# Expert weight loading in smaller transfers, and a rearranged slot loop on the tensor engine with weight offsets and load counts fetched one slot ahead

A Trainium2 kernel in raw Bass, reviewed for correctness before it was run.

## The reference

~~~python
import numpy as np
import jax
import jax.numpy as jnp
def _softmax(x, axis=-1):
    return jax.nn.softmax(x, axis=axis)
def _gelu(x):
    return jax.nn.gelu(x, approximate=True)
def _silu(x):
    return jax.nn.silu(x)
def _sigmoid(x):
    return jax.nn.sigmoid(x)
def _layernorm(x, axis=-1, eps=1e-05):
    m = jnp.mean(x, axis=axis, keepdims=True)
    v = jnp.var(x, axis=axis, keepdims=True)
    return (x - m) / jnp.sqrt(v + eps)
def _scatter_add(tgt, idx, src, axis=0):
    return tgt.at[idx].add(src)
def _segment_sum(src, seg, n):
    return jax.ops.segment_sum(src, seg, n)
kernel_name = 'mk_adaln_d1_jaxref_r8_64adff'
def setup_inputs(seed: int=0):
    np.random.seed(seed)
    _w = jnp.asarray
    def _L0_attn_setup():
        import jax, jax.numpy as jnp
        import numpy as np
        BATCH, SEQ, D_MODEL, D_STATE = (4, 512, 256, 128)
        key = jax.random.key(seed)
        kx, kb, kc = jax.random.split(key, 3)
        x = jax.random.normal(kx, (BATCH, SEQ, D_MODEL), dtype=jnp.float32)
        B = jax.random.normal(kb, (D_STATE, D_MODEL), dtype=jnp.float32) * 0.01
        C = jax.random.normal(kc, (D_MODEL, D_STATE), dtype=jnp.float32) * 0.01
        D = jnp.zeros((D_MODEL,), dtype=jnp.float32)
        return {'x': x, 'B': B, 'C': C, 'D': D}
    _L0_attn_in = _L0_attn_setup()
    def _L0_ffn_setup():
        import jax, jax.numpy as jnp
        import numpy as np
        B, S, H, I, E = (2, 64, 256, 512, 8)
        JITTER_EPS = 0.01
        NEG_INF = float('-inf')
        def _route(logits):
            max1 = jnp.max(logits, axis=-1, keepdims=True)
            ind1 = jnp.argmax(logits, axis=-1, keepdims=True)
            factor1 = jnp.maximum(jnp.abs(logits), max1)
            mask1 = (max1 - logits) / factor1 > 2.0 * JITTER_EPS
            gates1 = jax.nn.softmax(jnp.where(mask1, NEG_INF, logits), axis=-1)
            mult1 = jnp.take_along_axis(gates1, ind1, axis=-1)
            sel1_onehot = jax.nn.one_hot(ind1[..., 0], E, dtype=jnp.bool_)
            masked_scores = jnp.where(sel1_onehot, NEG_INF, logits)
            max2 = jnp.max(masked_scores, axis=-1, keepdims=True)
            ind2 = jnp.argmax(masked_scores, axis=-1, keepdims=True)
            factor2 = jnp.maximum(jnp.abs(logits), max2)
            mask2 = (max2 - masked_scores) / factor2 > 2.0 * JITTER_EPS
            gates2 = jax.nn.softmax(jnp.where(mask2, NEG_INF, masked_scores), axis=-1)
            mult2 = jnp.take_along_axis(gates2, ind2, axis=-1)
            return (jnp.concatenate([mult1, mult2], axis=-1), jnp.concatenate([ind1, ind2], axis=-1))
        key = jax.random.key(seed)
        ks = jax.random.split(key, 5)
        std = 0.02
        return {'hidden_states': jax.random.normal(ks[0], (B, S, H), jnp.float32), 'gate_w': jax.random.normal(ks[1], (E, H), jnp.float32) * std, 'w1': jax.random.normal(ks[2], (E, I, H), jnp.float32) * std, 'w2': jax.random.normal(ks[3], (E, H, I), jnp.float32) * std, 'w3': jax.random.normal(ks[4], (E, I, H), jnp.float32) * std}
    _L0_ffn_in = _L0_ffn_setup()
    _L0_c = _w((lambda *s: np.random.randn(*s).astype(np.float32) * 0.05)(4, 256))
    _L0_wmod = _w((lambda *s: np.random.randn(*s).astype(np.float32) * 0.05)(256, 6 * 256) * 256 ** (-0.5))
    _d = {'L0_attn_x': _L0_attn_in['x'], 'L0_attn_B': _L0_attn_in['B'], 'L0_attn_C': _L0_attn_in['C'], 'L0_attn_D': _L0_attn_in['D'], 'L0_ffn_gate_w': _L0_ffn_in['gate_w'], 'L0_ffn_w1': _L0_ffn_in['w1'], 'L0_ffn_w2': _L0_ffn_in['w2'], 'L0_ffn_w3': _L0_ffn_in['w3'], 'L0_c': _L0_c, 'L0_wmod': _L0_wmod}
    _x0 = _d['L0_attn_x']
    _d['L0_attn_x'] = jax.random.normal(jax.random.fold_in(jax.random.key(seed), 1), (4, 512, 256), dtype=_x0.dtype)
    del _x0
    return _d
def reference(L0_attn_x, L0_attn_B, L0_attn_C, L0_attn_D, L0_ffn_gate_w, L0_ffn_w1, L0_ffn_w2, L0_ffn_w3, L0_c, L0_wmod):
    def _L0_attn_ref(x, B, C, D):
        import jax, jax.numpy as jnp
        import numpy as np
        BATCH, SEQ, D_MODEL, D_STATE = (4, 512, 256, 128)
        state = jnp.tanh(jnp.einsum('bsd,nd->bsn', x, B))
        return jnp.einsum('bsn,dn->bsd', state, C) + D * x
    def _L0_ffn_ref(hidden_states, gate_w, w1, w2, w3):
        import jax, jax.numpy as jnp
        import numpy as np
        B, S, H, I, E = (2, 64, 256, 512, 8)
        JITTER_EPS = 0.01
        NEG_INF = float('-inf')
        def _route(logits):
            max1 = jnp.max(logits, axis=-1, keepdims=True)
            ind1 = jnp.argmax(logits, axis=-1, keepdims=True)
            factor1 = jnp.maximum(jnp.abs(logits), max1)
            mask1 = (max1 - logits) / factor1 > 2.0 * JITTER_EPS
            gates1 = jax.nn.softmax(jnp.where(mask1, NEG_INF, logits), axis=-1)
            mult1 = jnp.take_along_axis(gates1, ind1, axis=-1)
            sel1_onehot = jax.nn.one_hot(ind1[..., 0], E, dtype=jnp.bool_)
            masked_scores = jnp.where(sel1_onehot, NEG_INF, logits)
            max2 = jnp.max(masked_scores, axis=-1, keepdims=True)
            ind2 = jnp.argmax(masked_scores, axis=-1, keepdims=True)
            factor2 = jnp.maximum(jnp.abs(logits), max2)
            mask2 = (max2 - masked_scores) / factor2 > 2.0 * JITTER_EPS
            gates2 = jax.nn.softmax(jnp.where(mask2, NEG_INF, masked_scores), axis=-1)
            mult2 = jnp.take_along_axis(gates2, ind2, axis=-1)
            return (jnp.concatenate([mult1, mult2], axis=-1), jnp.concatenate([ind1, ind2], axis=-1))
        b, s, h = hidden_states.shape
        x = hidden_states.reshape(-1, h)
        logits = x @ gate_w.T
        mult, sel = _route(logits)
        combine = jnp.einsum('tk,tke->te', mult, jax.nn.one_hot(sel, E, dtype=x.dtype))
        h1 = jnp.einsum('th,eih->eti', x, w1)
        h3 = jnp.einsum('th,eih->eti', x, w3)
        act = jax.nn.silu(h1) * h3
        y = jnp.einsum('eti,ehi->eth', act, w2)
        out = jnp.einsum('eth,te->th', y, combine)
        return out.reshape(b, s, h)
    x = L0_attn_x
    mod = (_silu(L0_c) @ L0_wmod).reshape(L0_c.shape[0], 6, 1, -1)
    sa, ca, ga, sb, cb, gb = (mod[:, 0], mod[:, 1], mod[:, 2], mod[:, 3], mod[:, 4], mod[:, 5])
    ga = (2 * (ga >= 0) - 1) * jnp.maximum(jnp.abs(ga), 0.25)
    gb = (2 * (gb >= 0) - 1) * jnp.maximum(jnp.abs(gb), 0.25)
    h = _layernorm(x, axis=-1) * (1 + ca) + sa
    x = x + ga * _L0_attn_ref(h, L0_attn_B, L0_attn_C, L0_attn_D)
    h = _layernorm(x, axis=-1) * (1 + cb) + sb
    x = x + gb * _L0_ffn_ref(h, L0_ffn_gate_w, L0_ffn_w1, L0_ffn_w2, L0_ffn_w3)
    return x
_drawn_inputs = setup_inputs
def setup_inputs(seed=0):
    import zlib
    import numpy as np
    out = dict(_drawn_inputs(seed))
    spreads = {'L0_attn_D': (0.0, 0.33)}
    factors = {'L0_attn_B': 8.0,
     'L0_attn_C': 8.0,
     'L0_ffn_gate_w': 7.78,
     'L0_ffn_w1': 6.834,
     'L0_ffn_w2': 6.755,
     'L0_ffn_w3': 6.755}
    for name, (base, spread) in spreads.items():
        noise = np.random.default_rng([zlib.crc32(name.encode()), seed]).standard_normal(out[name].shape)
        drawn = base * np.exp(spread * noise) if base else spread * noise
        out[name] = jnp.asarray(drawn.astype(out[name].dtype))
    for name, factor in factors.items():
        out[name] = (out[name] * factor).astype(out[name].dtype)
    return out
~~~

## The kernel before

This version passed the check below.

Parts that the change does not touch are left out, as marked.

~~~python
from contextlib import ExitStack
import concourse.bass as bass
from concourse import mybir
P = 128
BATCH, SEQ, D, NSTATE = 4, 512, 256, 128
E, I, TOPK = 8, 512, 2
TOKENS = BATCH * SEQ
TILES = TOKENS // P
PB = SEQ // P
KD = D // P
KI = I // P
SLOT_TILES = TOKENS * TOPK // P + E - 1
W3 = KD * I
W2 = 2 * W3
WSTEP = W2 + KI * D
MROW = 3 * D
ROWS = 4
EPS = 1e-5
JITTER2 = 0.02
FAR = -3.0e38
F32 = mybir.dt.float32
BF16 = mybir.dt.bfloat16
F16 = mybir.dt.float16
I32 = mybir.dt.int32
U32 = mybir.dt.uint32
ALU = mybir.AluOpType
ACT = mybir.ActivationFunctionType
AX_X = mybir.AxisListType.X
C_ID = 0
C_UP = C_ID + P
C_IOTA = C_UP + P
C_TOK = C_IOTA + P
C_TIE = C_TOK + 2 * TILES
C_TRASH = C_TIE + E
C_END = C_TRASH + 1
def build(nc, x_in, bT_in, c_in, dT_in, gw_in, w_in, cond_in, wmod_in, const_in, out):
    ctx = ExitStack()
    with ctx:
        def sb(name, cols, dt=F32):
            return ctx.enter_context(nc.sbuf_tensor(name, [P, cols], dt))
        def sem(name):
            return ctx.enter_context(nc.semaphore(name))
        h2_dram = nc.dram_tensor("h2_gb_rows", (TOKENS, 2 * D), F32, kind="Internal").ap()
        mod_dram = nc.dram_tensor("mod_rows", (BATCH, 3 * D), F32, kind="Internal").ap()
        w = sb("experts", E * WSTEP)
        x = sb("x", TILES * D)
        wmod = sb("wmod", 2 * KD * MROW)
        const = sb("const", C_END)
        bT = sb("bT", KD * NSTATE)
# ... lines 50 to 54 left out
        WC = KD * BATCH
# ... lines 56 to 82 left out
        R = PB * E
        TE = TILES * E
        NP = TOPK * TILES
# ... lines 86 to 120 left out
        past = sb("past", SLOT_TILES * E)
        expert_f = sb("expert_f", SLOT_TILES)
        expert_off = sb("expert_off", SLOT_TILES, I32)
        load_need = sb("load_need", SLOT_TILES, I32)
        warm_in = sb("warm_in", 512, BF16)
        HV = 3 * SLOT_TILES
# ... lines 127 to 132 left out
        row_to = sb("row_to", SLOT_TILES, U32)
        from_now = sb("from_now", ROWS, U32)
        to_now = sb("to_now", 1, U32)
        rows = [work[:, 2 * n * D:2 * (n + 1) * D] for n in range(ROWS)]
        rest = work[:, 2 * ROWS * D:]
        rowsT = rest[:, 0:KD * P]
        y_gated = rest[:, KD * P:KD * P + D]
# ... lines 140 to 143 left out
        bank = [ctx.enter_context(nc.psum_tensor(f"bank{n}", [P, 512], F32)) for n in range(8)]
# ... lines 145 to 170 left out
        warm_set = sem("warm_up_operand_set")
        w_loaded = sem("expert_weights_loaded")
        consts_set = sem("pool_constants_set")
        mod_stored = sem("mod_rows_stored")
# ... lines 175 to 212 left out
        dve_done = sem("vector_step_done")
        below_ready = sem("distances_ready")
        expo_ready = sem("exponentials_ready")
        rank_ready = sem("ranks_psum_ready")
        count_ready = sem("expert_totals_ready")
        hot_ready = sem("slot_one_hots_ready")
        table_ps_ready = sem("slot_table_psum_ready")
        table_ready = sem("slot_tables_ready")
        idx_ready = sem("row_indices_copied")
        rows_loaded = [sem(f"rows_gathered{n}") for n in range(ROWS)]
        rowsT_ps_ready = sem("rowsT_psum_ready")
        rowsT_ready = sem("rowsT_ready")
        up1_ready = sem("up1_psum_ready")
        up3_ready = sem("up3_psum_ready")
        silu_ready = sem("silu_ready")
        act_ready = sem("act_ready")
        actT_ps_ready = sem("actT_psum_ready")
        actT_ready = sem("actT_ready")
        y_ready = sem("y_psum_ready")
        y_gated_ready = sem("y_gated_ready")
        y_added = sem("y_added_to_output")
        block = ctx.enter_context(nc.Block())
        LAST = SLOT_TILES - 1
        UNROLL = 4
        HEAD = 2 + (LAST - 2) % UNROLL
        assert UNROLL == ROWS and (LAST - HEAD) % UNROLL == 0
        @block.sync
        def _(sp):
            def x_rows(ap, b, n):
                return ap[b * SEQ:(b + n) * SEQ, :].rearrange("(j p) d -> p j d", p=P)
            def tiles(t, b, n):
                return t[:, b * PB * D:(b + n) * PB * D].rearrange("p (j d) -> p j d", d=D)
            def load_expert(e):
                sp.dma_start(w[:, bass.ds(e * WSTEP, WSTEP)], w_in[:, bass.ds(e * WSTEP, WSTEP)]).then_inc(w_loaded, 16)
            half = KD * MROW
            sp.dma_start(cond[:, :], cond_in).then_inc(cond_loaded, 16)
            sp.dma_start(tiles(x, 0, 1), x_rows(x_in, 0, 1)).then_inc(x_first_loaded, 16)
            sp.dma_start(wmod[:, 0:half], wmod_in[:, 0:half]).then_inc(wmod_a_loaded, 16)
            sp.dma_start(const[:, :], const_in).then_inc(const_loaded, 16)
            sp.dma_start(c_nat[:, :], c_in).then_inc(small_loaded, 16)
            sp.dma_start(bT[:, :], bT_in).then_inc(small_loaded, 16)
            sp.dma_start(dT[:, :], dT_in).then_inc(small_loaded, 16)
            sp.dma_start(gw[:, :], gw_in).then_inc(small_loaded, 16)
            sp.dma_start(wmod[:, half:2 * half], wmod_in[:, half:2 * half]).then_inc(wmod_b_loaded, 16)
            sp.dma_start(tiles(x, 1, 1), x_rows(x_in, 1, 1)).then_inc(x_second_loaded, 16)
            sp.dma_start(tiles(x, 2, 2), x_rows(x_in, 2, 2)).then_inc(x_rest_loaded, 16)
            sp.wait_ge(modrow_done, 1)
            sp.dma_start(mod_dram, mod_row[0:BATCH, MROW:2 * MROW]).then_inc(mod_stored, 16)
            sp.wait_ge(mod_stored, 16)
            sp.dma_start(mod_all[:, :], mod_dram.rearrange("(a b) c -> a (b c)", a=1).to_broadcast((P, BATCH * MROW)))\
                .then_inc(mod_spread, 16)
            sp.wait_ge(mod_spread, 16)
            with sp.Fori(0, BATCH) as b:
                sp.dma_start(h2_dram[bass.ds(b * SEQ, SEQ), D:2 * D].rearrange("(j p) d -> p j d", p=P),
                             mod_all[:, bass.ds(b * MROW + 2 * D, D)].unsqueeze(1).to_broadcast((P, PB, D)))\
                    .then_inc(gb_stored, 16)
            load_expert(0)
            with sp.Fori(0, BATCH) as b:
                sp.wait_ge(x1_ready, 2 * b + 2)
                sp.dma_start(out[bass.ds(b * SEQ, SEQ), :].rearrange("(j p) d -> p j d", p=P),
                             x[:, bass.ds(b * (PB * D), PB * D)].rearrange("p (j d) -> p j d", d=D))\
                    .then_inc(x1_stored, 16)
                sp.wait_ge(h2_ready, b + 1)
                sp.dma_start(h2_dram[bass.ds(b * SEQ, SEQ), 0:D].rearrange("(j p) d -> p j d", p=P),
                             h2[:, :].rearrange("p (j d) -> p j d", d=D)).then_inc(h2_stored, 16)
            with sp.Fori(1, E) as e:
                sp.wait_ge(w_loaded, 16 * e)
                load_expert(e)
        @block.gpsimd
        def _(pool):
            pool.memset(warm_in[:, :], 1.0).then_inc(warm_set, 1)
            pool.memset(minus_half[:, :], -0.5).then_inc(consts_set, 1)
            pool.memset(ones_b[:, :], 1.0).then_inc(consts_set, 1)
            for n in range(4):
                pool.memset(scan[n][:, 0:E], 0.0).then_inc(consts_set, 1)
            pool.wait_ge(consts_set, 6)
            def power1(b):
                pool.wait_ge(var_ready, b + 1)
                pool.tensor_tensor(rstd[:, :], var_eps[:, :], minus_half[:, :], ALU.pow).then_inc(rstd_ready, 1)
            def power2(b):
                pool.wait_ge(var2_ready, b + 1)
                pool.tensor_tensor(rstd2[:, :], var_eps2[:, :], minus_half[:, :], ALU.pow).then_inc(rstd2_ready, 1)
                pool.wait_ge(rstd2_ready, b + 1)
                pool.tensor_tensor(shift2[:, :], minus_mean2[:, :], rstd2[:, :], ALU.mult).then_inc(shift2_ready, 1)
            def modulate_h2(b):
                def row(m):
                    return mod_all[:, b * MROW + m * D:b * MROW + (m + 1) * D].unsqueeze(1).to_broadcast((P, PB, D))
                h3 = h2[:, :].rearrange("p (j d) -> p j d", d=D)
                pool.wait_ge(xhat2_ready, PB * (b + 1))
                if b:
                    pool.wait_ge(h2_stored, 16 * b)
                pool.tensor_tensor(h3, xhat2.rearrange("p (j d) -> p j d", d=D), row(1), ALU.mult).then_inc(h2_scaled, 1)
                pool.wait_ge(h2_scaled, b + 1)
                pool.tensor_tensor(h3, h3, row(0), ALU.add).then_inc(h2_ready, 1)
            power1(0)
            power1(1)
            for b in range(BATCH):
                if b + 2 < BATCH:
                    power1(b + 2)
                power2(b)
# ... lines 313 to 315 left out
            copies = pool.alloc_register("index_copies")
            def copy_index(now, table, s, count):
                pool.tensor_copy(now, table[:, bass.ds(s, 1)]).then_inc(idx_ready, 1)
                if count is None:
                    pool.reg_add(copies, copies, 1)
                    count = copies
                pool.wait_ge(gb_stored, 16 * BATCH)
                pool.wait_ge(idx_ready, count)
            def fetch(s, h, count=None):
                copy_index(from_now[:, h:h + 1], row_from, s, count)
                pool.indirect_dma_start(rows[h], None, h2_dram,
                                        bass.IndirectOffsetOnAxis(ap=from_now[:, h:h + 1], axis=0))\
                    .then_inc(rows_loaded[h], 16)
            def add_back(s, count=None):
                pool.wait_ge(y_gated_ready, s + 1)
                copy_index(to_now[:, :], row_to, s, count)
                pool.indirect_dma_start(out, bass.IndirectOffsetOnAxis(ap=to_now[:, :], axis=0), y_gated,
                                        None, compute_op=ALU.add).then_inc(y_added, 16)
            pool.wait_ge(table_ready, 1)
            pool.wait_ge(h2_stored, 16 * BATCH)
# ... lines 336 to 339 left out
            done = 3
            for s in range(1, HEAD):
                fetch(s + 2, (s + 2) % ROWS, done + 1)
                if s >= 2:
                    pool.wait_ge(y_added, 16 * (s - 1))
                add_back(s - 1, done + 2)
                done += 2
            pool.reg_mov(copies, done)
            with pool.Fori(0, (LAST - HEAD) // UNROLL - 1) as r:
                s0 = r * UNROLL + HEAD
                for u in range(UNROLL):
                    fetch(s0 + u + 2, (HEAD + u + 2) % ROWS)
                    pool.wait_ge(y_added, 16 * (s0 + u - 1))
                    add_back(s0 + u - 1)
            s0 = LAST - UNROLL
            done += 2 * (s0 - HEAD)
            for s in range(s0, LAST + 2):
                if s + 2 <= LAST:
                    fetch(s + 2, (s + 2) % ROWS, done + 1)
                    done += 1
                pool.wait_ge(y_added, 16 * (s - 1))
# ... lines 361 to 364 left out
        def _(act):
# ... lines 366 to 424 left out
            copy_rowsT(0)
            def tile(s, more=True):
                act.wait_ge(up1_ready, s + 1)
                act.activation(silu, up1_ps[:, :], ACT.Silu).then_inc(silu_ready, 1)
# ... lines 429 to 431 left out
                act.activation(actT, actT_ps[:, :], ACT.Copy).then_inc(actT_ready, 1)
            for s in range(HEAD):
                tile(s)
            with act.Fori(0, (LAST - HEAD) // UNROLL) as r:
                s0 = r * UNROLL + HEAD
                for u in range(UNROLL):
                    tile(s0 + u)
            tile(LAST, False)
        @block.tensor
        def _(pe):
# ... lines 442 to 448 left out
            def mod_rows(ps, half):
                for n, (col, width) in enumerate(((0, 512), (512, 256))):
                    for k in range(KD):
                        c0 = (half * KD + k) * MROW + col
                        last = pe.matmul(ps[n][0:BATCH, 0:width], cond_silu[:, k * BATCH:(k + 1) * BATCH],
                                         wmod[:, c0:c0 + width], start=(k == 0), stop=(k == KD - 1))
                return last
            def mod_columns(ps, ms):
                for n, m in enumerate(ms):
                    for c in range(KD):
                        last = pe.matmul(ps[:, n * WC + c * BATCH:n * WC + (c + 1) * BATCH],
                                         mod_row[0:BATCH, m * D + c * P:m * D + (c + 1) * P], ident[0:BATCH, 0:BATCH],
                                         start=True, stop=True)
                return last
            def keep_warm(n):
                for _ in range(n):
                    pe.matmul(warm_ps[:, :], warm_in[:, 0:P], warm_in[:, :], start=True, stop=True)
            def state_in(b):
                for k in range(KD):
# ... lines 468 to 471 left out
            def attn(b):
                pe.wait_ge(state_ready, b + 1)
                for q in range(PB):
                    o = attn_ps[q // 2]
                    c0 = (q % 2) * D
                    pe.matmul(o[:, c0:c0 + D], stateT[:, q * P:(q + 1) * P], c_ga[:, b * D:(b + 1) * D],
                              start=True, stop=False)
                    for k in range(KD):
                        last = pe.matmul(o[:, c0 + k * P:c0 + (k + 1) * P], hT[:, k * SEQ + q * P:k * SEQ + (q + 1) * P],
                                         diag[:, b * D + k * P:b * D + (k + 1) * P], start=False, stop=(k == KD - 1))
                    if q % 2:
                        last.then_inc(attn_ready, 1)
# ... lines 484 to 534 left out
                if b >= 1:
                    transpose_xhat2(b - 1)
                if b + 1 < BATCH:
                    state_in(b + 1)
            pe.wait_ge(logits_out, BATCH - 2)
            logits(BATCH - 2)
            transpose_xhat2(BATCH - 1)
            pe.wait_ge(logits_out, BATCH - 1)
            logits(BATCH - 1)
            pe.wait_ge(both_ready, 1)
            for j in range(TILES):
                last = pe.matmul(count_ps, ones_b[:, :], both[:, j * E:(j + 1) * E],
                                 start=(j == 0), stop=(j == TILES - 1))
            last.then_inc(count_ready, 1)
            pe.matmul(rank_ps, upper_b[:, :], both[:, :], start=True, stop=False)
            for d in range(1, TILES):
                last = pe.matmul(rank_ps[:, d * E:TE], ones_b[:, :], both[:, 0:TE - d * E],
                                 start=False, stop=(d == TILES - 1))
            last.then_inc(rank_ready, 1)
            for g in range(2):
                pe.wait_ge(hot_ready, g + 1)
                for n in range(g * NP // 2, (g + 1) * NP // 2):
                    last = pe.matmul(tab_ps[:, 0:HV], lo_hot[:, n * P:(n + 1) * P], hi_val[:, n * HV:(n + 1) * HV],
                                     start=(n == 0), stop=(n == NP - 1))
            last.then_inc(table_ps_ready, 1)
            keep_warm(20)
            def transpose_rows(s, h, count):
                pe.wait_ge(rows_loaded[h], count)
                for k in range(KD):
                    last = pe.transpose(rowsT_ps[:, k * P:(k + 1) * P], rows[h][:, k * P:(k + 1) * P], ident)
                last.then_inc(rowsT_ps_ready, 1)
            def weights_needed(s):
                return pe.value_load(load_need[0:1, bass.ds(s, 1)], min_val=16, max_val=16 * E)
            def up(s, off):
                pe.wait_ge(rowsT_ready, s + 1)
                pe.wait_ge(w_loaded, weights_needed(s))
                for m, ps, done in ((0, up1_ps, up1_ready), (W3, up3_ps, up3_ready)):
                    for k in range(KD):
                        last = pe.matmul(ps[:, :], rowsT[:, k * P:(k + 1) * P], w[:, bass.ds(off + m + k * I, I)],
                                         start=(k == 0), stop=(k == KD - 1))
                    last.then_inc(done, 1)
            def down(s, off):
                pe.wait_ge(actT_ready, s + 1)
                for k in range(KI):
                    last = pe.matmul(y_ps[:, 0:D], actT[:, k * P:(k + 1) * P], w[:, bass.ds(off + W2 + k * D, D)],
                                     start=(k == 0), stop=(k == KI - 1))
                last.then_inc(y_ready, 1)
            def transpose_act(s):
                pe.wait_ge(act_ready, s + 1)
                for k in range(KI):
                    last = pe.transpose(actT_ps[:, k * P:(k + 1) * P], act_[:, k * P:(k + 1) * P], ident)
                last.then_inc(actT_ps_ready, 1)
            def weight_column(s):
                return pe.value_load(expert_off[0:1, bass.ds(s, 1)], min_val=0, max_val=(E - 1) * WSTEP)
            pe.wait_ge(table_ready, 1)
            transpose_rows(0, 0, 16)
            before_off = None
            for s in range(HEAD):
                off = weight_column(s)
                up(s, off)
                transpose_rows(s + 1, (s + 1) % ROWS, 16 * ((s + 1) // ROWS + 1))
                if s >= 2:
                    pe.wait_ge(y_gated_ready, s - 1)
                if s >= 1:
                    down(s - 1, before_off)
                transpose_act(s)
                before_off = off
            with pe.Fori(0, (LAST - HEAD) // UNROLL) as r:
                s0 = r * UNROLL + HEAD
                before_off = weight_column(s0 - 1)
                for u in range(UNROLL):
                    s = s0 + u
                    off = weight_column(s)
                    up(s, off)
                    transpose_rows(s + 1, (HEAD + u + 1) % ROWS, 16 * (r + (HEAD + u + 1) // ROWS + 1))
                    pe.wait_ge(y_gated_ready, s - 1)
                    down(s - 1, before_off)
                    transpose_act(s)
                    before_off = off
            before_off, off = weight_column(LAST - 1), weight_column(LAST)
            up(LAST, off)
            pe.wait_ge(y_gated_ready, LAST - 1)
            down(LAST - 1, before_off)
            transpose_act(LAST)
            pe.wait_ge(y_gated_ready, LAST)
            down(LAST, off)
        @block.vector
        def _(dve):
            steps = [0]
            def link(ins):
                ins.then_inc(dve_done, 1)
                steps[0] += 1
                dve.wait_ge(dve_done, steps[0])
            def x_tile(b, q):
                return x[:, (b * PB + q) * D:(b * PB + q + 1) * D]
            def moments(st, mv):
                for q in range(PB):
                    last = dve.bn_aggr(mv[:, q * 2:(q + 1) * 2], st[:, q * 6:(q + 1) * 6])
                link(last)
            def statistics(b):
                for q in range(PB):
                    last = dve.bn_stats(stats[:, q * 6:(q + 1) * 6], x_tile(b, q))
                link(last)
                moments(stats, mean_var)
                dve.tensor_scalar(var_eps[:, :], mean_var[:, 1:2 * PB:2], EPS, None, ALU.add).then_inc(var_ready, 1)
            def normalize(b):
                dve.wait_ge(rstd_ready, b + 1)
                if b:
                    dve.wait_ge(xhatT_ready, KD * b)
                for q in range(PB):
                    last = dve.tensor_scalar(xhat[:, q * D:(q + 1) * D], x_tile(b, q),
                                             mean_var[:, 2 * q:2 * q + 1], rstd[:, q:q + 1],
                                             ALU.subtract, ALU.mult)
                last.then_inc(xhat_ready, 1)
            def residual(b):
                for g in range(2):
                    dve.wait_ge(attn_ready, 2 * b + g + 1)
                    xs = x[:, (b * PB + 2 * g) * D:(b * PB + 2 * g + 2) * D]
                    dve.tensor_tensor(xs, attn_ps[g][:, :], xs, ALU.add).then_inc(x1_ready, 1)
                    dve.wait_ge(x1_ready, 2 * b + g + 1)
                    for q in (2 * g, 2 * g + 1):
# ... lines 656 to 658 left out
                if b:
                    dve.wait_ge(shift2_ready, b)
                dve.tensor_scalar(minus_mean2[:, :], mean_var2[:, 0:2 * PB:2], -1.0, None, ALU.mult)
                dve.tensor_scalar(var_eps2[:, :], mean_var2[:, 1:2 * PB:2], EPS, None, ALU.add).then_inc(var2_ready, 1)
            def copy_logits(b):
                dve.wait_ge(logits_ready, b + 1)
                dve.tensor_copy(logit[:, b * R:(b + 1) * R], logit_ps).then_inc(logits_out, 1)
            def clamp_gate(out_, in_, t_sign, t_abs):
                dve.tensor_scalar(t_sign, in_, 0.0, 2.0, ALU.is_ge, ALU.mult)
                link(dve.tensor_copy(out_, in_))
                link(dve.scalar_tensor_tensor(t_abs, out_, -1.0, out_, ALU.mult, ALU.max))
                link(dve.tensor_scalar(t_abs, t_abs, 0.25, None, ALU.max))
                return dve.scalar_tensor_tensor(out_, t_sign, -1.0, t_abs, ALU.add, ALU.mult)
            dve.wait_ge(x_first_loaded, 16)
            statistics(0)
            normalize(0)
            dve.wait_ge(row_a_ready, 1)
            dve.tensor_copy(mod_row[0:BATCH, 0:D], row_a_ps[0][0:BATCH, 0:D])
            dve.tensor_scalar(mod_row[0:BATCH, D:2 * D], row_a_ps[0][0:BATCH, D:2 * D], 1.0, None, ALU.add)\
                .then_inc(row_a_done, 1)
            dve.wait_ge(const_loaded, 16)
# ... lines 680 to 688 left out
            dve.tensor_tensor(ga_d[:, :].rearrange("p (k b) -> p k b", b=BATCH),
                              ga.rearrange("p (k b) -> p k b", b=BATCH),
                              dT[:, :].unsqueeze(2).to_broadcast((P, KD, BATCH)), ALU.mult).then_inc(ga_d_ready, 1)
            for b in range(BATCH):
                for k in range(KD):
                    last = dve.tensor_scalar(c_scaled[:, (b * KD + k) * P:(b * KD + k + 1) * P],
                                             c_nat[:, k * P:(k + 1) * P],
                                             mod_col[:, 2 * WC + k * BATCH + b:2 * WC + k * BATCH + b + 1], None, ALU.mult)
                if b % 2:
                    last.then_inc(c_scaled_ready, 1)
            dve.wait_ge(row_b_ready, 1)
            g0, g1 = row_b_ps
            dve.tensor_copy(mod_row[0:BATCH, MROW:MROW + D], g0[0:BATCH, 0:D])
            dve.tensor_scalar(mod_row[0:BATCH, MROW + D:MROW + 2 * D], g0[0:BATCH, D:2 * D], 1.0, None, ALU.add)\
                .then_inc(row_b_done, 1)
            dve.wait_ge(col_b_ready, 1)
# ... lines 705 to 721 left out
            def je(ap):
                return ap.rearrange("p (j e) -> p j e", e=E)
            def over_e(ap):
                return ap.unsqueeze(2).to_broadcast((P, TILES, E))
            tie_w = const[:, C_TIE:C_TIE + E].unsqueeze(1).to_broadcast((P, TILES, E))
            link(dve.scalar_tensor_tensor(logit_abs[:, :], logit[:, 0:TE], -1.0, logit[:, 0:TE], ALU.mult, ALU.max))
            for c in range(TOPK):
                score = logit[:, c * TE:(c + 1) * TE]
# ... lines 730 to 733 left out
                link(dve.tensor_tensor(je(picks), je(score), over_e(tops), ALU.is_equal))
                link(dve.tensor_tensor(je(tie[:, :]), je(picks), tie_w, ALU.mult))
                link(dve.tensor_reduce(tie_max[:, :], je(tie[:, :]), AX_X, ALU.max))
                link(dve.tensor_tensor(je(picks), je(tie[:, :]), over_e(tie_max[:, :]), ALU.is_equal))
                if c == 0:
                    link(dve.scalar_tensor_tensor(logit[:, TE:2 * TE], picks, FAR, score, ALU.mult, ALU.add))
            dve.tensor_tensor(both[:, :], pick[:, 0:TE], pick[:, TE:2 * TE], ALU.add).then_inc(both_ready, 1)
            for c in range(TOPK):
                score = logit[:, c * TE:(c + 1) * TE]
# ... lines 743 to 747 left out
                link(dve.scalar_tensor_tensor(keep[:, c * TE:(c + 1) * TE], scale[:, :], JITTER2, far,
                                              ALU.mult, ALU.is_ge))
            dve.wait_ge(count_ready, 1)
            dve.wait_ge(consts_set, 6)
            link(dve.tensor_scalar(cnt_i[:, :], count_ps, float(P - 1), None, ALU.add))
            link(dve.tensor_scalar(tiles_i[:, :], cnt_i[:, :], 7, None, ALU.arith_shift_right))
            link(dve.tensor_copy(scan[0][:, E:2 * E], tiles_i[:, :]))
            for n, d in enumerate((1, 2, 4)):
                link(dve.tensor_tensor(scan[n + 1][:, E:2 * E], scan[n][:, E:2 * E], scan[n][:, E - d:2 * E - d],
                                       ALU.add))
            end_tile = scan[3][:, E:2 * E]
            link(dve.tensor_tensor(first_tile[:, :], end_tile, scan[0][:, E:2 * E], ALU.subtract))
            dve.wait_ge(rank_ready, 1)
            dve.tensor_tensor(rank_pick[:, :].rearrange("p (c r) -> p c r", r=TE),
                              pick[:, :].rearrange("p (c r) -> p c r", r=TE),
                              rank_ps.unsqueeze(1).to_broadcast((P, 2, TE)), ALU.mult)
            link(dve.tensor_tensor(je(first_pick[:, :]), je(pick[:, :]),
                                   first_tile[:, :].unsqueeze(1).to_broadcast((P, NP, E)), ALU.mult))
            dve.tensor_reduce(rank[:, :], je(rank_pick[:, :]), AX_X, ALU.add)
            link(dve.tensor_reduce(first_of[:, :], je(first_pick[:, :]), AX_X, ALU.add))
            link(dve.tensor_copy(rank_i[:, :], rank[:, :]))
            dve.tensor_scalar(lo_i[:, :], rank_i[:, :], P - 1, None, ALU.bitwise_and)
            link(dve.tensor_scalar(hi_i[:, :], rank_i[:, :], 7, None, ALU.arith_shift_right))
            dve.tensor_copy(lo_h[:, :], lo_i[:, :])
            link(dve.tensor_copy(hi_part[:, :], hi_i[:, :]))
            link(dve.tensor_tensor(hi_h[:, :], first_of[:, :], hi_part[:, :], ALU.add))
            dve.wait_ge(expo_ready, TOPK)
            link(dve.tensor_tensor(keep[:, :], keep[:, :], expo[:, :], ALU.mult))
            link(dve.tensor_reduce(expo_sum[:, :], je(keep[:, :]), AX_X, ALU.add))
            link(dve.reciprocal(gate[:, :], expo_sum[:, :]))
            link(dve.tensor_copy(gate_hi[:, :], gate[:, :]))
            link(dve.tensor_tensor(gate_rest[:, :], gate[:, :], gate_hi[:, :], ALU.subtract))
            link(dve.tensor_scalar(gate_lo[:, :], gate_rest[:, :], 2048.0, None, ALU.mult))
            half = NP // 2
            def by_tile(ap, g):
                return ap[:, g * half:(g + 1) * half].unsqueeze(2).to_broadcast((P, half, SLOT_TILES))
            for g in range(2):
                dve.tensor_tensor(lo_hot[:, g * half * P:(g + 1) * half * P].rearrange("p (n l) -> p n l", l=P),
                                  iota_h[:, :].unsqueeze(1).to_broadcast((P, half, P)),
                                  lo_h[:, g * half:(g + 1) * half].unsqueeze(2).to_broadcast((P, half, P)),
                                  ALU.is_equal)
                hots = hi_hot[:, g * half * SLOT_TILES:(g + 1) * half * SLOT_TILES]\
                    .rearrange("p (n s) -> p n s", s=SLOT_TILES)
                vals = hi_val[:, g * half * HV:(g + 1) * half * HV].rearrange("p (n v) -> p n v", v=HV)
                link(dve.tensor_tensor(hots, iota_h[:, 0:SLOT_TILES].unsqueeze(1).to_broadcast((P, half, SLOT_TILES)),
                                       by_tile(hi_h, g), ALU.is_equal))
                for m, val in enumerate((tok_h, gate_hi, gate_lo)):
                    last = dve.tensor_tensor(vals[:, :, m * SLOT_TILES:(m + 1) * SLOT_TILES], hots, by_tile(val, g),
                                             ALU.mult)
                last.then_inc(hot_ready, 1)
            iota = const[:, C_IOTA:C_IOTA + P]
            link(dve.tensor_tensor(past[0:1, :].rearrange("p (s e) -> p s e", e=E),
                                   iota[0:1, 0:SLOT_TILES].unsqueeze(2).to_broadcast((1, SLOT_TILES, E)),
                                   end_tile[0:1, :].unsqueeze(1).to_broadcast((1, SLOT_TILES, E)), ALU.is_ge))
            link(dve.tensor_reduce(expert_f[0:1, :], past[0:1, :].rearrange("p (s e) -> p s e", e=E), AX_X, ALU.add))
            link(dve.tensor_scalar(expert_f[0:1, :], expert_f[0:1, :], float(E - 1), None, ALU.min))
            dve.tensor_scalar(expert_off[0:1, :], expert_f[0:1, :], float(WSTEP), None, ALU.mult)
            dve.tensor_scalar(load_need[0:1, :], expert_f[0:1, :], 16.0, 16.0, ALU.mult, ALU.add)
            dve.wait_ge(table_ps_ready, 1)
            link(dve.tensor_copy(slot_tab[:, :], tab_ps[:, 0:HV]))
            token1 = slot_tab[:, 0:SLOT_TILES]
            dve.tensor_scalar(row_from[:, :], token1, -1.0, 0.0, ALU.add, ALU.max)
            link(dve.tensor_scalar(empty[:, :], token1, 0.0, const[:, C_TRASH:C_TRASH + 1], ALU.is_equal, ALU.mult))
            dve.scalar_tensor_tensor(row_to[:, :], token1, -1.0, empty[:, :], ALU.add, ALU.add)\
                .then_inc(table_ready, 1)
            link(dve.scalar_tensor_tensor(slot_gate[:, :], slot_tab[:, 2 * SLOT_TILES:3 * SLOT_TILES], 1.0 / 2048.0,
                                          slot_tab[:, SLOT_TILES:2 * SLOT_TILES], ALU.mult, ALU.add))
            def gate_up(s):
                dve.wait_ge(silu_ready, s + 1)
                dve.wait_ge(up3_ready, s + 1)
                dve.tensor_tensor(act_, silu, up3_ps[:, :], ALU.mult).then_inc(act_ready, 1)
            def gate_y(s, h, wait_added=True):
                dve.wait_ge(y_ready, s + 1)
                if wait_added:
                    dve.wait_ge(y_added, 16 * s)
                dve.scalar_tensor_tensor(y_gated, y_ps[:, 0:D], slot_gate[:, bass.ds(s, 1)], rows[h][:, D:2 * D],
                                         ALU.mult, ALU.mult).then_inc(y_gated_ready, 1)
            gate_up(0)
            gate_up(1)
            gate_y(0, 0, False)
            for s in range(2, HEAD):
                gate_up(s)
                gate_y(s - 1, (s - 1) % ROWS)
            with dve.Fori(0, (LAST - HEAD) // UNROLL) as r:
                s0 = r * UNROLL + HEAD
                for u in range(UNROLL):
                    gate_up(s0 + u)
                    gate_y(s0 + u - 1, (HEAD + u - 1) % ROWS)
            gate_up(LAST)
            gate_y(LAST - 1, (LAST - 1) % ROWS)
            gate_y(LAST, LAST % ROWS)
def kernel(**inputs):
    import numpy as np
    import concourse.bacc as bacc
    from concourse.bass_utils import run_bass_kernel_spmd
    def rows_by_chunk(a):
        c = a.shape[0] // P
        return np.ascontiguousarray(a.reshape(c, P, -1).transpose(1, 0, 2).reshape(P, -1))
    def experts(a):
        t = a.transpose(0, 2, 1)
        e, n, m = t.shape
        return t.reshape(e, n // P, P, m).transpose(2, 0, 1, 3).reshape(P, e, -1)
    arr = {k: np.asarray(v) for k, v in inputs.items()}
    const = np.zeros((P, C_END), np.float32)
# ... lines 852 to 854 left out
    const[:, C_TOK:C_TOK + 2 * TILES] = 1 + np.arange(P)[:, None] + P * np.tile(np.arange(TILES), 2)
    const[:, C_TIE:C_TIE + E] = E - np.arange(E)
    const[:, C_TRASH] = TOKENS + 1 + np.arange(P)
    feeds = {
# ... lines 859 to 862 left out
        "gw_in": rows_by_chunk(arr["L0_ffn_gate_w"].T),
        "w_in": np.concatenate([experts(arr["L0_ffn_" + n]) for n in ("w1", "w3", "w2")], axis=2).reshape(P, -1),
        "cond_in": rows_by_chunk(arr["L0_c"].T),
        "wmod_in": np.concatenate([rows_by_chunk(arr["L0_wmod"][:, h * MROW:(h + 1) * MROW]) for h in range(2)], axis=1),
        "const_in": const,
    }
    nc = bacc.Bacc("TRN2", target_bir_lowering=False, num_devices=1)
    aps = [nc.dram_tensor(n, a.shape, F32, kind="ExternalInput").ap() for n, a in feeds.items()]
    out = nc.dram_tensor("out", (TOKENS + P, D), F32, kind="ExternalOutput").ap()
    build(nc, *aps, out)
    r = run_bass_kernel_spmd(nc, [feeds], core_ids=[0])
    return r.results[0]["out"][:TOKENS].reshape(BATCH, SEQ, D)
~~~

## The change

Each expert's weights now arrive as `PIECES = 3` equal column blocks, so no single weight transfer sits in front of the row gathers for long. The count that the tensor engine waits for on `w_loaded` is scaled to match. On the tensor engine the slot loop becomes `step(s)`, which reads the weight column and load count of slot s+1 before the transposes of that step. It then ends with `up(s + 1, …)`, so the register loads no longer stand directly in front of the up projection.

~~~diff
--- before.py
+++ after.py
@@ -13,8 +13,9 @@
 W3 = KD * I
 W2 = 2 * W3
 WSTEP = W2 + KI * D
 MROW = 3 * D
+PIECES = 3
 ROWS = 4
 EPS = 1e-5
 JITTER2 = 0.02
 FAR = -3.0e38
@@ -241,10 +242,11 @@
             def x_rows(ap, b, n):
                 return ap[b * SEQ:(b + n) * SEQ, :].rearrange("(j p) d -> p j d", p=P)
             def tiles(t, b, n):
                 return t[:, b * PB * D:(b + n) * PB * D].rearrange("p (j d) -> p j d", d=D)
-            def load_expert(e):
-                sp.dma_start(w[:, bass.ds(e * WSTEP, WSTEP)], w_in[:, bass.ds(e * WSTEP, WSTEP)]).then_inc(w_loaded, 16)
+            def load_piece(n):
+                part = WSTEP // PIECES
+                sp.dma_start(w[:, bass.ds(n * part, part)], w_in[:, bass.ds(n * part, part)]).then_inc(w_loaded, 16)
             half = KD * MROW
             sp.dma_start(cond[:, :], cond_in).then_inc(cond_loaded, 16)
             sp.dma_start(tiles(x, 0, 1), x_rows(x_in, 0, 1)).then_inc(x_first_loaded, 16)
             sp.dma_start(wmod[:, 0:half], wmod_in[:, 0:half]).then_inc(wmod_a_loaded, 16)
@@ -265,20 +267,20 @@
             with sp.Fori(0, BATCH) as b:
                 sp.dma_start(h2_dram[bass.ds(b * SEQ, SEQ), D:2 * D].rearrange("(j p) d -> p j d", p=P),
                              mod_all[:, bass.ds(b * MROW + 2 * D, D)].unsqueeze(1).to_broadcast((P, PB, D)))\
                     .then_inc(gb_stored, 16)
-            load_expert(0)
+            load_piece(0)
             with sp.Fori(0, BATCH) as b:
                 sp.wait_ge(x1_ready, 2 * b + 2)
                 sp.dma_start(out[bass.ds(b * SEQ, SEQ), :].rearrange("(j p) d -> p j d", p=P),
                              x[:, bass.ds(b * (PB * D), PB * D)].rearrange("p (j d) -> p j d", d=D))\
                     .then_inc(x1_stored, 16)
                 sp.wait_ge(h2_ready, b + 1)
                 sp.dma_start(h2_dram[bass.ds(b * SEQ, SEQ), 0:D].rearrange("(j p) d -> p j d", p=P),
                              h2[:, :].rearrange("p (j d) -> p j d", d=D)).then_inc(h2_stored, 16)
-            with sp.Fori(1, E) as e:
-                sp.wait_ge(w_loaded, 16 * e)
-                load_expert(e)
+            with sp.Fori(1, PIECES * E) as n:
+                sp.wait_ge(w_loaded, 16 * n)
+                load_piece(n)
         @block.gpsimd
         def _(pool):
             pool.memset(warm_in[:, :], 1.0).then_inc(warm_set, 1)
             pool.memset(minus_half[:, :], -0.5).then_inc(consts_set, 1)
@@ -563,12 +565,12 @@
                 for k in range(KD):
                     last = pe.transpose(rowsT_ps[:, k * P:(k + 1) * P], rows[h][:, k * P:(k + 1) * P], ident)
                 last.then_inc(rowsT_ps_ready, 1)
             def weights_needed(s):
-                return pe.value_load(load_need[0:1, bass.ds(s, 1)], min_val=16, max_val=16 * E)
-            def up(s, off):
+                return pe.value_load(load_need[0:1, bass.ds(s, 1)], min_val=16 * PIECES, max_val=16 * PIECES * E)
+            def up(s, off, need):
                 pe.wait_ge(rowsT_ready, s + 1)
-                pe.wait_ge(w_loaded, weights_needed(s))
+                pe.wait_ge(w_loaded, need)
                 for m, ps, done in ((0, up1_ps, up1_ready), (W3, up3_ps, up3_ready)):
                     for k in range(KD):
                         last = pe.matmul(ps[:, :], rowsT[:, k * P:(k + 1) * P], w[:, bass.ds(off + m + k * I, I)],
                                          start=(k == 0), stop=(k == KD - 1))
@@ -587,38 +589,36 @@
             def weight_column(s):
                 return pe.value_load(expert_off[0:1, bass.ds(s, 1)], min_val=0, max_val=(E - 1) * WSTEP)
             pe.wait_ge(table_ready, 1)
             transpose_rows(0, 0, 16)
-            before_off = None
-            for s in range(HEAD):
-                off = weight_column(s)
-                up(s, off)
-                transpose_rows(s + 1, (s + 1) % ROWS, 16 * ((s + 1) // ROWS + 1))
+            up(0, weight_column(0), weights_needed(0))
+            def step(s, h, count, off, with_down=True):
+                off = off + [weight_column(s + 1)]
+                need = weights_needed(s + 1)
+                transpose_rows(s + 1, h, count)
+                if with_down:
+                    down(s - 1, off[0])
+                transpose_act(s)
+                up(s + 1, off[2], need)
+                return off[1:]
+            off = [None, weight_column(0)]
+            off = step(0, 1, 16, off, False)
+            for s in range(1, HEAD):
                 if s >= 2:
                     pe.wait_ge(y_gated_ready, s - 1)
-                if s >= 1:
-                    down(s - 1, before_off)
-                transpose_act(s)
-                before_off = off
+                off = step(s, (s + 1) % ROWS, 16 * ((s + 1) // ROWS + 1), off)
             with pe.Fori(0, (LAST - HEAD) // UNROLL) as r:
                 s0 = r * UNROLL + HEAD
-                before_off = weight_column(s0 - 1)
+                off = [weight_column(s0 - 1), weight_column(s0)]
                 for u in range(UNROLL):
                     s = s0 + u
-                    off = weight_column(s)
-                    up(s, off)
-                    transpose_rows(s + 1, (HEAD + u + 1) % ROWS, 16 * (r + (HEAD + u + 1) // ROWS + 1))
                     pe.wait_ge(y_gated_ready, s - 1)
-                    down(s - 1, before_off)
-                    transpose_act(s)
-                    before_off = off
-            before_off, off = weight_column(LAST - 1), weight_column(LAST)
-            up(LAST, off)
+                    off = step(s, (HEAD + u + 1) % ROWS, 16 * (r + (HEAD + u + 1) // ROWS + 1), off)
             pe.wait_ge(y_gated_ready, LAST - 1)
-            down(LAST - 1, before_off)
+            down(LAST - 1, weight_column(LAST - 1))
             transpose_act(LAST)
             pe.wait_ge(y_gated_ready, LAST)
-            down(LAST, off)
+            down(LAST, weight_column(LAST))
         @block.vector
         def _(dve):
             steps = [0]
             def link(ins):
@@ -801,9 +801,9 @@
                                    end_tile[0:1, :].unsqueeze(1).to_broadcast((1, SLOT_TILES, E)), ALU.is_ge))
             link(dve.tensor_reduce(expert_f[0:1, :], past[0:1, :].rearrange("p (s e) -> p s e", e=E), AX_X, ALU.add))
             link(dve.tensor_scalar(expert_f[0:1, :], expert_f[0:1, :], float(E - 1), None, ALU.min))
             dve.tensor_scalar(expert_off[0:1, :], expert_f[0:1, :], float(WSTEP), None, ALU.mult)
-            dve.tensor_scalar(load_need[0:1, :], expert_f[0:1, :], 16.0, 16.0, ALU.mult, ALU.add)
+            dve.tensor_scalar(load_need[0:1, :], expert_f[0:1, :], 16.0 * PIECES, 16.0 * PIECES, ALU.mult, ALU.add)
             dve.wait_ge(table_ps_ready, 1)
             link(dve.tensor_copy(slot_tab[:, :], tab_ps[:, 0:HV]))
             token1 = slot_tab[:, 0:SLOT_TILES]
             dve.tensor_scalar(row_from[:, :], token1, -1.0, 0.0, ALU.add, ALU.max)
~~~

## The check

The check is the build for the chip, then a run in the instruction-level simulator with its race detector on. The run must end, and the outputs must be finite and agree with the reference within bounds. The ways it can end:

A. it passes
B. a data race: two accesses to the same memory (SBUF, PSUM or DRAM) that nothing orders, a PSUM bank conflict among them
C. a semaphore race: a wait that different increments can meet, or an increment or clear that is not ordered with a wait and can change what the wait sees
D. deadlock or hang: instructions wait on each other for ever, whether the build finds the cycle, the simulator stops, or the run times out
E. NaN or inf turns up in an output or on the way
F. wrong values: finite, but they differ from the reference by more than the check allows
G. a read of memory that was never written or still holds another tile's data, or an access out of bounds
H. the build refuses the kernel: no space, an operand or instruction that the hardware rules do not allow, or a check of the builder such as low-precision accumulation
I. the chip stops the program with an error

## The review, before the run

Sizes: SLOT_TILES = 39, LAST = 38, HEAD = 2, so nine trips of four cover s = 2..37. WSTEP = 3072, so `part` is 1024 with no remainder. The 24 pieces end at 23·1024 + 1024 = 24576 = E·WSTEP, which is in bounds for both `w` and `w_in`.

**`w_loaded` counts.** Expert e consists of pieces 3e..3e+2, so it is complete at 16·3·(e+1) = 48e + 48. `load_need` computes `expert_f * 48 + 48`, which is 48..384 and exact. The `value_load` limits are 48 and 384.

The Trainium skill's DMA page warns that two transfers in flight on one semaphore can satisfy each other's count. Here `sp.wait_ge(w_loaded, 16 * n)` precedes `load_piece(n)` for n = 1..23, so at most one piece is outstanding. Reaching 48(e+1) therefore proves pieces 0..3e+2 have landed. The largest value, 384, is below the 624 that `y_added` already reaches.

**SP queue.** Only piece 0 is issued before the x1/h2 loop; the others follow it. These waits depend on nothing but earlier pieces, so no cycle arises. Loading later is safe here: `w` is a buffer of its own, and the matmuls that read it stand behind the wait on `w_loaded`.

**Tensor order.** The old order was up(s), rows(s+1), wait, down(s-1), act(s), up(s+1). Unrolling `step` gives:
- up(0), rows(1), act(0), up(1)
- rows(2), down(0), act(1), up(2)
- wait, rows(3), down(1), act(2), up(3), and so on

The matmuls and transposes keep their order. Only the `y_gated_ready` wait moves, ahead of the row transposes.

**Deadlock from the moved wait.** Before rows(s+1) the engine needs gate_y(s-2).
- On the vector engine that follows gate_up(s-1), which needs up(s-1). It also needs down(s-2). Both are already issued.
- It needs `y_added` ≥ 16(s-2), meaning add_back(s-3). On the pool queue that follows fetch(s) and needs gate_y(s-3), which the previous step already waited for.
- ScalarE reaches silu(s-1) through actT(s-2), whose transpose was issued earlier.

None of these waits on rows(s+1), so there is no cycle.

**Single buffers.**
- `y_ps`: down(s-1) still follows `y_gated_ready` ≥ s-1. The tail waits for 37 before down(37) and 38 before down(38). down(0) is the first use.
- `up1_ps`/`up3_ps`: up(s+1) follows transpose_act(s), which waits `act_ready` ≥ s+1, so silu(s) and gate_up(s) have read them.
- `rowsT`: rows(s+1) is issued after up(s), and up(s+1) waits `rowsT_ready` ≥ s+2.
- `actT`/`actT_ps`: down(s-1) waits `actT_ready` ≥ s and precedes transpose_act(s).

**Indices.** `step` enters with [col(s-1), col(s)] and appends col(s+1). down takes `off[0]`, up takes `off[2]`, and `off[1:]` is returned. Step 0 carries None but skips down. Each trip reloads s0-1 and s0, and the tail reloads 37 and 38. The largest table index is 38. The row-buffer counts `16 * (r + (HEAD + u + 1) // ROWS + 1)` equal 16((s+1)//4 + 1).

**Tables.** All offset and count reads come after `pe.wait_ge(table_ready, 1)`, as before. Arithmetic on the data is untouched, so NaN and value risks are unchanged.

**Least trusted place.** Register pressure on the tensor engine. Three column offsets and one load count are now live together across a step, where there were two offsets and a short-lived count. Four values plus loop expressions look modest, but the allocator's limit is not visible. The moved `y_gated_ready` wait comes second; the trace above closes it.

Chances: A 90%, B 2%, C 1%, D 2%, E 0.5%, F 1%, G 0.5%, H 2.5%, I 0.5%.

Forecast: A

## The result

The version passed the check.

## Why

Two things changed: the weight load, in the size and order of its transfers and the units in which `w_loaded` counts, and the grouping of the tensor engine's slot loop. The version before passed, so only these can bring new risk.

**Piece counts.** `WSTEP` is 3072 and `part` is 1024, the same width as `W3`. Pieces 3e, 3e+1 and 3e+2 are therefore exactly expert e's w1, w3 and w2 blocks. `load_need` is `expert_f * 48 + 48`, and 48(e+1) is the count after piece 3e+2. `up` waits with `pe.wait_ge(w_loaded, need)`, and the later `down` of that slot reads the same expert, so this one wait covers w2 too.

With the factor left at 16, there and in the limits of `value_load`, expert 0 would be let through after piece 0 alone. The matmuls into `up3_ps` would then read w3 columns with nothing ordering them after their load (not run).

**One piece in flight.** `sp.wait_ge(w_loaded, 16 * n)` stands before `load_piece(n)` for n = 1..23, and `load_piece(0)` goes first. A count of 48(e+1) can then be met in only one way. Without that wait, increments of a later piece could fill the count while an earlier piece was still landing (not run).

**PSUM reuse.** `step(s)` ends with `up(s + 1)`, which overwrites `up1_ps` and `up3_ps`. Before it, `transpose_act(s)` waits `act_ready` ≥ s+1. That increment sits on the vector multiply, which reads `up3_ps` and follows the wait on `silu_ready`, so both banks have been read. If `up` stood before `transpose_act`, that order would no longer protect vector's read of `up3_ps` (not run).

`y_ps` keeps its guard: `pe.wait_ge(y_gated_ready, s - 1)` still stands ahead of `down(s-1)`, and the tail waits for 37 before `down(37)` and 38 before `down(38)`.

**The moved wait.** It now stands before the transposes of rows s+1. It needs gate_y(s-2), hence `down(s-2)`, which the tensor engine issued one step earlier. It also needs gate_up(s-1), hence `up(s-1)` and the transposes of act(s-2) before it, and the add of slot s-3. None of these needs rows s+1.

Asking for s instead of s-1 would hang. In code order the wait comes first and `down(s-1)` comes inside the `step` after it. The wait would need gate_y(s-1), which needs that `down` (not run).

**Offsets.** Inside `step` the list is columns s-1, s and s+1. `down` takes `off[0]`, `up` takes `off[2]`, and `off[1:]` goes on. Each trip reloads s0-1 and s0, so no value from an earlier trip is carried over the back edge. Using `off[1]` in `down` would take the wrong w2 wherever slots s-1 and s belong to different experts (not run).

**Register use.** More loaded values are live at once than before. The build accepted them.

The evidence does not settle how much register room is left, nor whether the change saves time. Part of the scalar engine's block is left out, so its order rests on the unchanged code that passed before.

## On a chip

The pass does not show whether smaller transfers and earlier register loads save time on a chip; nothing shown measures that. The Trainium skill's page "DMA: Bandwidth & Descriptors" says only the full count of 16 proves that a transfer has landed, and the code's one-piece-at-a-time wait keeps that reading valid on hardware. No chip run is shown.

## The review in hindsight

The review was right. Two steps decided it. The first was the arithmetic that ties 48e + 48 to the end of piece 3e+2, together with the wait that keeps one piece outstanding. The second was unrolling `step` into the old order of matmuls and transposes, which reduced the new loop to a moved wait that could be traced.

There are two small looseness points. The sentence "Only the `y_gated_ready` wait moves" is too strong: the reads of `expert_off` and `load_need` for slot s+1 also move, to before the transposes. The review covers them elsewhere, since they stay behind `pe.wait_ge(table_ready, 1)` and the tables are not rewritten afterwards.

The review also justified the largest count, 384, by the 624 of `y_added`. The add that brings it to 624 lies in lines left out; the highest wait that the printed code shows is for 608, as in `gate_y(LAST, LAST % ROWS)`, which is above 384 as well.

Register pressure, named as least trusted, was a fair choice, because nothing in the printed code bounds it. The build settled it.

## What to carry to other kernels

When one transfer is split into several on the same semaphore, rescale every count that waits on it, including counts held in a table and the limits of the register load. Check too that no piece which a wait does not count can be in flight while the pieces that it counts are still landing. When a loop is regrouped to look ahead, unroll head, first trip and tail into one flat order, compare it with the old one, and trace every wait that moved back to work already issued.
